# A change to a kernel

A Trainium2 kernel in Tile. Each change is traced through the code before it is run; then its result is given, and at the end why.

## The inputs

From the reference program:

~~~python
kernel_name = 'mk_seq_postln_d1_jaxref_r8_f17f9a'
_drawn_inputs = setup_inputs
def setup_inputs(seed: int=0):
    np.random.seed(seed)
    _w = jnp.asarray
    def _L0_attn_setup():
        import jax, jax.numpy as jnp
        import numpy as np
        H, KV, HD, HID = (32, 8, 128, 512)
        THETA, FACTOR, HI_FF, LO_FF, ORIG_MAX = (500000.0, 8.0, 4.0, 1.0, 1024)
        def _llama3_inv_freq():
            inv = 1.0 / THETA ** (np.arange(0, HD, 2, dtype=np.float64) / HD)
            wavelen = 2.0 * np.pi / inv
            low_wl = ORIG_MAX / LO_FF
            high_wl = ORIG_MAX / HI_FF
            smooth = (ORIG_MAX / wavelen - LO_FF) / (HI_FF - LO_FF)
            scaled = np.where(wavelen > low_wl, inv / FACTOR, inv)
            mid = (wavelen <= low_wl) & (wavelen >= high_wl)
            scaled = np.where(mid, (1 - smooth) * inv / FACTOR + smooth * inv, scaled)
            return scaled.astype(np.float32)
        def _rope_cos_sin(T):
            inv = _llama3_inv_freq()
            pos = np.arange(T, dtype=np.float32)
            freqs = pos[:, None] * inv[None, :]
            emb = np.concatenate([freqs, freqs], axis=-1)
            return (jnp.asarray(np.cos(emb)), jnp.asarray(np.sin(emb)))
        def _rotate_half(x):
            x1, x2 = jnp.split(x, 2, axis=-1)
            return jnp.concatenate([-x2, x1], axis=-1)
        key = jax.random.key(seed)
        ks = jax.random.split(key, 5)
        s = 1.0 / np.sqrt(HID)
        return {'x': jax.random.normal(ks[0], (1, 256, HID), jnp.float32), 'wq': jax.random.normal(ks[1], (HID, H * HD), jnp.float32) * s, 'wk': jax.random.normal(ks[2], (HID, KV * HD), jnp.float32) * s, 'wv': jax.random.normal(ks[3], (HID, KV * HD), jnp.float32) * s, 'wo': jax.random.normal(ks[4], (H * HD, HID), jnp.float32) * s}
    _L0_attn_in = _L0_attn_setup()
    def _L0_ffn_setup():
        import jax, jax.numpy as jnp
        import numpy as np
        RMS_EPS = 1e-05
        key = jax.random.key(seed)
        k1, k2, k3, k4 = jax.random.split(key, 4)
        B, S, H, I = (1, 256, 512, 1792)
        x = jax.random.normal(k1, (B, S, H), dtype=jnp.float32)
        ln_w = jnp.ones((H,), dtype=jnp.float32)
        gate_w = jax.random.normal(k2, (I, H), dtype=jnp.float32) * 0.02
        up_w = jax.random.normal(k3, (I, H), dtype=jnp.float32) * 0.02
        down_w = jax.random.normal(k4, (H, I), dtype=jnp.float32) * 0.02
        return {'x': x, 'ln_w': ln_w, 'gate_w': gate_w, 'up_w': up_w, 'down_w': down_w}
    _L0_ffn_in = _L0_ffn_setup()
    _d = {'L0_attn_x': _L0_attn_in['x'], 'L0_attn_wq': _L0_attn_in['wq'], 'L0_attn_wk': _L0_attn_in['wk'], 'L0_attn_wv': _L0_attn_in['wv'], 'L0_attn_wo': _L0_attn_in['wo'], 'L0_ffn_ln_w': _L0_ffn_in['ln_w'], 'L0_ffn_gate_w': _L0_ffn_in['gate_w'], 'L0_ffn_up_w': _L0_ffn_in['up_w'], 'L0_ffn_down_w': _L0_ffn_in['down_w']}
    _x0 = _d['L0_attn_x']
    _d['L0_attn_x'] = jax.random.normal(jax.random.fold_in(jax.random.key(seed), 1), (1, 1024, 512), dtype=_x0.dtype)
    del _x0
    return _d
def setup_inputs(seed=0):
    import zlib
    import numpy as np
    out = dict(_drawn_inputs(seed))
    spreads = {'L0_ffn_ln_w': (1.0, 0.2)}
    factors = {}
    for name, (base, spread) in spreads.items():
        noise = np.random.default_rng([zlib.crc32(name.encode()), seed]).standard_normal(out[name].shape)
        drawn = base * np.exp(spread * noise) if base else spread * noise
        out[name] = jnp.asarray(drawn.astype(out[name].dtype))
    for name, factor in factors.items():
        out[name] = (out[name] * factor).astype(out[name].dtype)
    return out
~~~

## The kernel

This version passes the check below.

~~~python
import math
from contextlib import ExitStack
import concourse.bass as bass
import concourse.tile as tile
from concourse import mybir
from concourse._compat import with_exitstack
from concourse.masks import make_identity
F32 = mybir.dt.float32
AF = mybir.ActivationFunctionType
ALU = mybir.AluOpType
AX = mybir.AxisListType
PSUM = bass.MemoryType.PSUM
P = 128
T = 1024
HID = 512
HEADS = 32
KV = 8
HD = 128
REP = HEADS // KV
INNER = 1792
NT = T // P
NC = HID // P
NI = INNER // P
W = 512
Q = 32
B = P // Q
EPS = 1e-5
MASKED = -3.0e38
@with_exitstack
def kernel_body(
    ctx: ExitStack,
    tc: tile.TileContext,
    x: bass.AP,
    wq: bass.AP,
    wk: bass.AP,
    wv: bass.AP,
    wo: bass.AP,
    ln_w: bass.AP,
    gate_t: bass.AP,
    up_t: bass.AP,
    down_t: bass.AP,
    rope_cos: bass.AP,
    rope_sin: bass.AP,
    out: bass.AP,
):
    nc = tc.nc
    scale = 1.0 / math.sqrt(HD)
    const = ctx.enter_context(tc.tile_pool(name="const", bufs=1))
    keep = ctx.enter_context(tc.tile_pool(name="keep", bufs=1))
    wp = ctx.enter_context(tc.tile_pool(name="wp", bufs=4))
    small = ctx.enter_context(tc.tile_pool(name="small", bufs=8))
    ps_s = ctx.enter_context(tc.tile_pool(name="ps_s", bufs=2, space=PSUM))
    ps_m = ctx.enter_context(tc.tile_pool(name="ps_m", bufs=4, space=PSUM))
    def pair(name):
        return ps_s.tile([P, 2 * W], F32, tag="pair", name=name)
    def mbank(name):
        return ps_m.tile([P, W], F32, tag="mbank", name=name)
    def stat(tag, name):
        return small.tile([P, 1], F32, tag=tag, name=name)
    def weight(name, src):
        rows, cols = src.shape
        t = wp.tile([P, 4, W], F32, tag="w", name=name)
        nc.sync.dma_start(
            t[:, : rows // P, :cols], src.rearrange("(c p) f -> p c f", p=P)
        )
        return t
    res = [keep.tile([P, HID], F32, tag=f"res{i}", name=f"res{i}") for i in range(NT)]
    for i in range(NT):
        nc.sync.dma_start(res[i], x[i * P : (i + 1) * P, :])
    ident = const.tile([P, P], F32, tag="ident", name="ident")
    make_identity(nc, ident)
    mask = const.tile([P, Q], F32, tag="mask", name="mask")
    nc.gpsimd.memset(mask, 0.0)
    for h in range(REP):
        nc.gpsimd.affine_select(
            mask[h * Q : (h + 1) * Q, :],
            mask[h * Q : (h + 1) * Q, :],
            pattern=[[-1, Q]],
            base=0,
            channel_multiplier=1,
            compare_op=ALU.is_ge,
            fill=MASKED,
        )
    eps = const.tile([P, 1], F32, tag="eps", name="eps")
    nc.gpsimd.memset(eps, EPS)
    lnw = const.tile([P, NC], F32, tag="lnw", name="lnw")
    with ExitStack() as att:
        ap = att.enter_context(tc.tile_pool(name="ap", bufs=1))
        pp = att.enter_context(tc.tile_pool(name="pp", bufs=3))
        xp = att.enter_context(tc.tile_pool(name="xp", bufs=1))
        yp = att.enter_context(tc.tile_pool(name="yp", bufs=3))
        op = att.enter_context(tc.tile_pool(name="op", bufs=2))
        cos = ap.tile([P, T], F32, tag="cos", name="cos")
        sin = ap.tile([P, T], F32, tag="sin", name="sin")
        xT = ap.tile([P, NC, T], F32, tag="xT", name="xT")
        def group_weights(g):
            wk_g = ap.tile([P, NC, HD], F32, tag="wk", name=f"wk{g}")
            nc.sync.dma_start(
                wk_g,
                wk[:, g * HD : (g + 1) * HD].rearrange("(c p) f -> p c f", p=P),
            )
            cols = slice(g * REP * HD, (g + 1) * REP * HD)
            return wk_g, weight(f"wq{g}", wq[:, cols]), weight(f"wo{g}", wo[cols, :])
        wv_h = weight("wv0", wv[:, :W])
        loaded = group_weights(0)
        nc.sync.dma_start(cos, rope_cos)
        nc.sync.dma_start(sin, rope_sin)
        nc.sync.dma_start(lnw, ln_w.rearrange("(c p) -> p c", p=P))
        for i in range(NT):
            pt = mbank(f"xt_ps{i}").rearrange("p (c t) -> p c t", c=NC)
            for c in range(NC):
                nc.tensor.transpose(pt[:, c, :], res[i][:, c * P : (c + 1) * P], ident)
            nc.vector.tensor_copy(xT[:, :, i * P : (i + 1) * P], pt)
        def values(h, w):
            v = ap.tile([P, NT, W], F32, tag="v", name=f"v{h}")
            for j in range(NT):
                pv = mbank(f"v_ps{h}_{j}")
                for c in range(NC):
                    nc.tensor.matmul(
                        pv,
                        lhsT=xT[:, c, j * P : (j + 1) * P],
                        rhs=w[:, c, :],
                        start=(c == 0),
                        stop=(c == NC - 1),
                    )
                nc.scalar.copy(v[:, j, :], pv)
            return v
        def project(dst, w, cols, name):
            for h in range(T // W):
                ts = slice(h * W, (h + 1) * W)
                ps = mbank(f"{name}_ps{h}")
                for c in range(NC):
                    nc.tensor.matmul(
                        ps,
                        lhsT=w[:, c, cols],
                        rhs=xT[:, c, ts],
                        start=(c == 0),
                        stop=(c == NC - 1),
                    )
                a = op.tile([P, W], F32, tag="rope_a", name=f"{name}_a{h}")
                b = op.tile([P, W], F32, tag="rope_b", name=f"{name}_b{h}")
                nc.vector.tensor_tensor(a, ps, cos[:, ts], ALU.mult)
                nc.vector.tensor_tensor(b[:64, :], ps[64:, :], sin[64:, ts], ALU.mult)
                nc.vector.tensor_tensor(b[64:, :], ps[:64, :], sin[:64, ts], ALU.mult)
                nc.gpsimd.tensor_tensor(dst(h, a), dst(h, a, a), dst(h, a, b), ALU.add)
        def keys_at(kT):
            def at(h, _, src=None):
                return kT[:, h * W : (h + 1) * W] if src is None else src
            return at
        def queries_at(qT, head):
            def at(h, _, src=None):
                if src is None:
                    n = W // Q
                    return qT[:, h * n : (h + 1) * n, head, :]
                return src.rearrange("p (n q) -> p n q", q=Q)
            return at
        def scores(g, t, qT, kT, x):
            n = (t + 1) * Q
            u = f"{g}_{t}"
            s = pair(f"s{u}")
            for k0 in range(0, n, W):
                k1 = min(n, k0 + W)
                nc.tensor.matmul(
                    s[:, k0:k1],
                    lhsT=qT[:, t, :, :].rearrange("p h q -> p (h q)"),
                    rhs=kT[:, k0:k1],
                    start=True,
                    stop=True,
                )
            nc.vector.tensor_tensor(s[:, t * Q : n], s[:, t * Q : n], mask, ALU.add)
            nmax = stat("nmax", f"nmax{u}")
            nc.vector.tensor_reduce(nmax, s[:, :n], AX.X, ALU.max, negate=True)
            p = pp.tile([P, T], F32, tag="p", name=f"p{u}")
            total = stat("total", f"total{u}")
            nc.scalar.activation(p[:, :n], s[:, :n], AF.Exp, bias=nmax, accum_out=total)
            share = stat("share", f"share{u}")
            nc.vector.reciprocal(share, total)
            nc.gpsimd.tensor_scalar(
                p[:, :n], p[:, :n], share, 1.0, ALU.mult, ALU.mult
            )
            nc.vector.transpose(
                x[:, : t + 1, t % B, :],
                p[:, :n].rearrange("p (b k) -> p b k", k=Q),
            )
        def gather(g, i, x):
            y = yp.tile([P, NT, REP, P], F32, tag="y", name=f"y{g}_{i}")
            for h in range(REP):
                for b in range(B):
                    nc.sync.dma_start(
                        y[b * Q : (b + 1) * Q, : i + 1, h, :],
                        x[h * Q : (h + 1) * Q, b : B * (i + 1) : B, :, :].rearrange(
                            "p j t q -> p j (t q)"
                        ),
                    )
            return y
        def values_steps(g, i, y):
            u = f"{g}_{i}"
            bank = []
            oT = op.tile([P, REP, P], F32, tag="oT", name=f"oT{u}")
            col = (g % 4) * HD
            def weigh(j):
                if j == 0:
                    bank.append(mbank(f"o{u}"))
                o = bank[0]
                nc.tensor.matmul(
                    o,
                    lhsT=vs[g // 4][:, j, col : col + HD],
                    rhs=y[:, j, :, :].rearrange("p h q -> p (h q)"),
                    start=(j == 0),
                    stop=(j == i),
                )
                if j == i:
                    nc.scalar.copy(oT.rearrange("p h q -> p (h q)"), o)
            return [lambda j=j: weigh(j) for j in range(i + 1)], oT
        def project_out(g, i, oT, wo_g):
            y = mbank(f"y{g}_{i}")
            for h in range(REP):
                nc.tensor.matmul(
                    y,
                    lhsT=oT[:, h, :],
                    rhs=wo_g[:, h, :],
                    start=(h == 0),
                    stop=(h == REP - 1),
                )
            nc.vector.tensor_tensor(res[i], y, res[i], ALU.add)
        vs = {0: values(0, wv_h)}
        steps, after, ready = [], None, None
        for g in range(KV):
            wk_g, wq_g, wo_g = loaded
            nc.gpsimd.tensor_scalar(wk_g, wk_g, scale, 1.0, ALU.mult, ALU.mult)
            kT = ap.tile([P, T], F32, tag="kT", name=f"kT{g}")
            project(keys_at(kT), wk_g, slice(0, HD), f"k{g}")
            qT = ap.tile([P, T // Q, REP, Q], F32, tag="qT", name=f"qT{g}")
            for h in range(REP):
                project(queries_at(qT, h), wq_g, slice(h * HD, (h + 1) * HD), f"q{g}_{h}")
            if g + 1 == KV // 2:
                wv_h = weight("wv1", wv[:, W:])
            if g + 1 < KV:
                loaded = group_weights(g + 1)
            for i in range(NT):
                if g == KV // 2 and i == 1:
                    vs[1] = values(1, wv_h)
                x = xp.tile([P, T // Q, B, Q], F32, tag="x", name=f"x{g}_{i}")
                for b in range(1, B):
                    nc.gpsimd.memset(x[:, i * B + b, :b, :], 0.0)
                for b in range(B):
                    scores(g, i * B + b, qT, kT, x)
                    if b == 0 and ready is not None:
                        project_out(*ready)
                        ready = None
                    if b:
                        for step in steps[
                            (b - 1) * len(steps) // 3 : b * len(steps) // 3
                        ]:
                            step()
                ready = after
                y = gather(g, i, x)
                steps, oT = values_steps(g, i, y)
                after = (g, i, oT, wo_g)
        if ready is not None:
            project_out(*ready)
        for step in steps:
            step()
        project_out(*after)
    with ExitStack() as ffn:
        fp = ffn.enter_context(tc.tile_pool(name="fp", bufs=1))
        gp = ffn.enter_context(tc.tile_pool(name="gp", bufs=3))
        nT = fp.tile([P, NC, T], F32, tag="nT", name="nT")
        hT = fp.tile([P, NI, T], F32, tag="hT", name="hT")
        def statistics(i, name):
            parts = small.tile([P, 6], F32, tag="bn", name=f"{name}_bn{i}")
            nc.vector.bn_stats(parts, res[i])
            mv = small.tile([P, 2], F32, tag="mv", name=f"{name}_mv{i}")
            nc.vector.bn_aggr(mv, parts)
            return mv
        def rstd(var, factor, name):
            r = stat("rstd", name)
            nc.scalar.activation(r, var, AF.Sqrt, bias=eps, scale=factor)
            nc.vector.reciprocal(r, r)
            return r
        for i in range(NT):
            mv = statistics(i, "ln1")
            r = rstd(mv[:, 1:2], 1.0, f"ln1_r{i}")
            nc.vector.tensor_scalar(
                res[i], res[i], mv[:, 0:1], r, ALU.subtract, ALU.mult
            )
            sq = gp.tile([P, HID], F32, tag="sq", name=f"sq{i}")
            total = stat("total", f"sqsum{i}")
            nc.scalar.activation(sq, res[i], AF.Square, accum_out=total)
            r = rstd(total, 1.0 / HID, f"rms_r{i}")
            n = gp.tile([P, HID], F32, tag="n", name=f"n{i}")
            nc.vector.tensor_scalar(n, res[i], r, None, ALU.mult)
            pt = mbank(f"nt_ps{i}").rearrange("p (c t) -> p c t", c=NC)
            for c in range(NC):
                nc.tensor.transpose(pt[:, c, :], n[:, c * P : (c + 1) * P], ident)
            for c in range(NC):
                nc.vector.tensor_scalar(
                    nT[:, c, i * P : (i + 1) * P],
                    pt[:, c, :],
                    lnw[:, c : c + 1],
                    None,
                    ALU.mult,
                )
        for i0 in range(0, INNER, W):
            i1 = min(INNER, i0 + W)
            wg = weight(f"wg{i0}", gate_t[:, i0:i1])
            wu = weight(f"wu{i0}", up_t[:, i0:i1])
            for m in range(i0 // P, i1 // P):
                cols = slice(m * P - i0, (m + 1) * P - i0)
                for h in range(T // W):
                    ts = slice(h * W, (h + 1) * W)
                    gu = pair(f"gu{m}_{h}")
                    for k, w in enumerate((wg, wu)):
                        for c in range(NC):
                            nc.tensor.matmul(
                                gu[:, k * W : (k + 1) * W],
                                lhsT=w[:, c, cols],
                                rhs=nT[:, c, ts],
                                start=(c == 0),
                                stop=(c == NC - 1),
                            )
                    s = gp.tile([P, W], F32, tag="silu", name=f"silu{m}_{h}")
                    nc.scalar.activation(s, gu[:, :W], AF.Silu)
                    nc.vector.tensor_tensor(hT[:, m, ts], gu[:, W:], s, ALU.mult)
        wd = [
            weight(f"wd{i0}", down_t[i0 : min(INNER, i0 + W), :])
            for i0 in range(0, INNER, W)
        ]
        for i in range(NT):
            y = mbank(f"f{i}")
            for m in range(NI):
                nc.tensor.matmul(
                    y,
                    lhsT=hT[:, m, i * P : (i + 1) * P],
                    rhs=wd[m // 4][:, m % 4, :],
                    start=(m == 0),
                    stop=(m == NI - 1),
                )
            nc.vector.tensor_tensor(res[i], y, res[i], ALU.add)
            mv = statistics(i, "ln2")
            r = rstd(mv[:, 1:2], 1.0, f"ln2_r{i}")
            o = gp.tile([P, HID], F32, tag="o", name=f"o{i}")
            nc.vector.tensor_scalar(o, res[i], mv[:, 0:1], r, ALU.subtract, ALU.mult)
            nc.sync.dma_start(out[i * P : (i + 1) * P, :], o)
def _rope_tables():
    import numpy as np
    theta, factor, hi_ff, lo_ff, orig_max = 500000.0, 8.0, 4.0, 1.0, 1024
    inv = 1.0 / theta ** (np.arange(0, HD, 2, dtype=np.float64) / HD)
    wavelen = 2.0 * np.pi / inv
    low_wl = orig_max / lo_ff
    high_wl = orig_max / hi_ff
    smooth = (orig_max / wavelen - lo_ff) / (hi_ff - lo_ff)
    scaled = np.where(wavelen > low_wl, inv / factor, inv)
    mid = (wavelen <= low_wl) & (wavelen >= high_wl)
    scaled = np.where(mid, (1 - smooth) * inv / factor + smooth * inv, scaled)
    freqs = np.arange(T, dtype=np.float32)[:, None] * scaled.astype(np.float32)[None, :]
    cos, sin = np.cos(freqs).T, np.sin(freqs).T
    return (
        np.ascontiguousarray(np.concatenate([cos, cos])),
        np.ascontiguousarray(np.concatenate([sin, -sin])),
    )
def kernel(**inputs):
    import numpy as np
    from concourse import bacc
    from concourse.bass_utils import run_bass_kernel_spmd
    given = {k: np.asarray(a) for k, a in inputs.items()}
    cos, sin = _rope_tables()
    arrays = {
        "x": given["L0_attn_x"].reshape(T, HID),
        "wq": given["L0_attn_wq"],
        "wk": given["L0_attn_wk"],
        "wv": given["L0_attn_wv"],
        "wo": given["L0_attn_wo"],
        "ln_w": given["L0_ffn_ln_w"],
        "gate_t": given["L0_ffn_gate_w"].T,
        "up_t": given["L0_ffn_up_w"].T,
        "down_t": given["L0_ffn_down_w"].T,
        "rope_cos": cos,
        "rope_sin": sin,
    }
    arrays = {k: np.ascontiguousarray(a) for k, a in arrays.items()}
    nc = bacc.Bacc("TRN2", target_bir_lowering=False, num_devices=1)
    args = [
        nc.dram_tensor(k, a.shape, mybir.dt.from_np(a.dtype), kind="ExternalInput").ap()
        for k, a in arrays.items()
    ]
    out = nc.dram_tensor("out", (T, HID), F32, kind="ExternalOutput").ap()
    with tile.TileContext(nc) as tc:
        kernel_body(tc, *args, out)
    r = run_bass_kernel_spmd(nc, [arrays], core_ids=[0])
    return r.results[0]["out"].reshape(1, T, HID)
~~~

## The check

Each version is built for the chip and then run in the instruction-level simulator with its race detector on. The run must end, and the outputs must be finite and agree with the reference within bounds. A version can fail by a data race, a semaphore race, a deadlock, NaN or inf, wrong values, a read of memory that it has not written, or a refusal by the build. The simulator fills memory that was never written with NaN and refuses most reads of bytes that still belong to an earlier tile. Tile gives a tile its slot at its first write; tiles of one tag take their slots in the order in which the code first writes them, while other ready work may be reordered; a deadlock over slots is found when the kernel is built.

## Change 1, to the kernel above

~~~diff
--- before.py
+++ after.py
@@ -24,6 +24,9 @@
 W = 512
 Q = 32
 B = P // Q
+VW = 2 * HD
+LAG = 2
+WB = 3
 EPS = 1e-5
 MASKED = -3.0e38
 @with_exitstack
@@ -47,7 +50,7 @@
     scale = 1.0 / math.sqrt(HD)
     const = ctx.enter_context(tc.tile_pool(name="const", bufs=1))
     keep = ctx.enter_context(tc.tile_pool(name="keep", bufs=1))
-    wp = ctx.enter_context(tc.tile_pool(name="wp", bufs=4))
+    wp = ctx.enter_context(tc.tile_pool(name="wp", bufs=WB))
     small = ctx.enter_context(tc.tile_pool(name="small", bufs=8))
     ps_s = ctx.enter_context(tc.tile_pool(name="ps_s", bufs=2, space=PSUM))
     ps_m = ctx.enter_context(tc.tile_pool(name="ps_m", bufs=4, space=PSUM))
@@ -57,9 +60,9 @@
         return ps_m.tile([P, W], F32, tag="mbank", name=name)
     def stat(tag, name):
         return small.tile([P, 1], F32, tag=tag, name=name)
-    def weight(name, src):
+    def weight(name, src, pool=wp):
         rows, cols = src.shape
-        t = wp.tile([P, 4, W], F32, tag="w", name=name)
+        t = pool.tile([P, 4, W], F32, tag="w", name=name)
         nc.sync.dma_start(
             t[:, : rows // P, :cols], src.rearrange("(c p) f -> p c f", p=P)
         )
@@ -87,12 +90,19 @@
     with ExitStack() as att:
         ap = att.enter_context(tc.tile_pool(name="ap", bufs=1))
         pp = att.enter_context(tc.tile_pool(name="pp", bufs=3))
-        xp = att.enter_context(tc.tile_pool(name="xp", bufs=1))
+        xp = att.enter_context(tc.tile_pool(name="xp", bufs=2))
         yp = att.enter_context(tc.tile_pool(name="yp", bufs=3))
         op = att.enter_context(tc.tile_pool(name="op", bufs=2))
         cos = ap.tile([P, T], F32, tag="cos", name="cos")
         sin = ap.tile([P, T], F32, tag="sin", name="sin")
         xT = ap.tile([P, NC, T], F32, tag="xT", name="xT")
+        def value_weights(h):
+            wv_h = ap.tile([P, NC, VW], F32, tag="wv", name=f"wv{h}")
+            nc.sync.dma_start(
+                wv_h,
+                wv[:, h * VW : (h + 1) * VW].rearrange("(c p) f -> p c f", p=P),
+            )
+            return wv_h
         def group_weights(g):
             wk_g = ap.tile([P, NC, HD], F32, tag="wk", name=f"wk{g}")
             nc.sync.dma_start(
@@ -101,7 +111,7 @@
             )
             cols = slice(g * REP * HD, (g + 1) * REP * HD)
             return wk_g, weight(f"wq{g}", wq[:, cols]), weight(f"wo{g}", wo[cols, :])
-        wv_h = weight("wv0", wv[:, :W])
+        wv_h = value_weights(0)
         loaded = group_weights(0)
         nc.sync.dma_start(cos, rope_cos)
         nc.sync.dma_start(sin, rope_sin)
@@ -112,9 +122,9 @@
                 nc.tensor.transpose(pt[:, c, :], res[i][:, c * P : (c + 1) * P], ident)
             nc.vector.tensor_copy(xT[:, :, i * P : (i + 1) * P], pt)
         def values(h, w):
-            v = ap.tile([P, NT, W], F32, tag="v", name=f"v{h}")
+            v = ap.tile([P, NT, VW], F32, tag="v", name=f"v{h}")
             for j in range(NT):
-                pv = mbank(f"v_ps{h}_{j}")
+                pv = mbank(f"v_ps{h}_{j}")[:, :VW]
                 for c in range(NC):
                     nc.tensor.matmul(
                         pv,
@@ -197,14 +207,14 @@
             u = f"{g}_{i}"
             bank = []
             oT = op.tile([P, REP, P], F32, tag="oT", name=f"oT{u}")
-            col = (g % 4) * HD
+            col = (g % 2) * HD
             def weigh(j):
                 if j == 0:
                     bank.append(mbank(f"o{u}"))
                 o = bank[0]
                 nc.tensor.matmul(
                     o,
-                    lhsT=vs[g // 4][:, j, col : col + HD],
+                    lhsT=vs[g // 2][:, j, col : col + HD],
                     rhs=y[:, j, :, :].rearrange("p h q -> p (h q)"),
                     start=(j == 0),
                     stop=(j == i),
@@ -224,7 +234,11 @@
                 )
             nc.vector.tensor_tensor(res[i], y, res[i], ALU.add)
         vs = {0: values(0, wv_h)}
-        steps, after, ready = [], None, None
+        pending, ready = [], None
+        def finish_one():
+            g, i, y, wo_g = pending.pop(0)
+            steps, oT = values_steps(g, i, y)
+            return steps, (g, i, oT, wo_g)
         for g in range(KV):
             wk_g, wq_g, wo_g = loaded
             nc.gpsimd.tensor_scalar(wk_g, wk_g, scale, 1.0, ALU.mult, ALU.mult)
@@ -233,38 +247,38 @@
             qT = ap.tile([P, T // Q, REP, Q], F32, tag="qT", name=f"qT{g}")
             for h in range(REP):
                 project(queries_at(qT, h), wq_g, slice(h * HD, (h + 1) * HD), f"q{g}_{h}")
-            if g + 1 == KV // 2:
-                wv_h = weight("wv1", wv[:, W:])
+            if g % 2:
+                wv_h = value_weights(g // 2 + 1) if g + 1 < KV else None
             if g + 1 < KV:
                 loaded = group_weights(g + 1)
             for i in range(NT):
-                if g == KV // 2 and i == 1:
-                    vs[1] = values(1, wv_h)
+                if g and g % 2 == 0 and i == LAG:
+                    vs[g // 2] = values(g // 2, wv_h)
                 x = xp.tile([P, T // Q, B, Q], F32, tag="x", name=f"x{g}_{i}")
                 for b in range(1, B):
                     nc.gpsimd.memset(x[:, i * B + b, :b, :], 0.0)
+                steps, after = finish_one() if len(pending) == LAG else ([], None)
                 for b in range(B):
                     scores(g, i * B + b, qT, kT, x)
                     if b == 0 and ready is not None:
                         project_out(*ready)
-                        ready = None
                     if b:
                         for step in steps[
                             (b - 1) * len(steps) // 3 : b * len(steps) // 3
                         ]:
                             step()
                 ready = after
-                y = gather(g, i, x)
-                steps, oT = values_steps(g, i, y)
-                after = (g, i, oT, wo_g)
-        if ready is not None:
+                pending.append((g, i, gather(g, i, x), wo_g))
+        while pending:
             project_out(*ready)
-        for step in steps:
-            step()
-        project_out(*after)
+            steps, ready = finish_one()
+            for step in steps:
+                step()
+        project_out(*ready)
     with ExitStack() as ffn:
         fp = ffn.enter_context(tc.tile_pool(name="fp", bufs=1))
         gp = ffn.enter_context(tc.tile_pool(name="gp", bufs=3))
+        fw = ffn.enter_context(tc.tile_pool(name="fw", bufs=6))
         nT = fp.tile([P, NC, T], F32, tag="nT", name="nT")
         hT = fp.tile([P, NI, T], F32, tag="hT", name="hT")
         def statistics(i, name):
@@ -303,8 +317,8 @@
                 )
         for i0 in range(0, INNER, W):
             i1 = min(INNER, i0 + W)
-            wg = weight(f"wg{i0}", gate_t[:, i0:i1])
-            wu = weight(f"wu{i0}", up_t[:, i0:i1])
+            wg = weight(f"wg{i0}", gate_t[:, i0:i1], fw if i0 else wp)
+            wu = weight(f"wu{i0}", up_t[:, i0:i1], fw if i0 else wp)
             for m in range(i0 // P, i1 // P):
                 cols = slice(m * P - i0, (m + 1) * P - i0)
                 for h in range(T // W):
@@ -323,7 +337,7 @@
                     nc.scalar.activation(s, gu[:, :W], AF.Silu)
                     nc.vector.tensor_tensor(hT[:, m, ts], gu[:, W:], s, ALU.mult)
         wd = [
-            weight(f"wd{i0}", down_t[i0 : min(INNER, i0 + W), :])
+            weight(f"wd{i0}", down_t[i0 : min(INNER, i0 + W), :], fw)
             for i0 in range(0, INNER, W)
         ]
         for i in range(NT):
~~~

### Trace

1. Hunks in order.
   - New constants: VW=256, LAG=2, WB=3.
   - `wp` goes from 4 to 3 slots of tag "w" (8192 B each).
   - `weight` gains `pool=wp`.
   - `xp` goes from 1 to 2 slots of 16384 B.
   - `value_weights` adds tag "wv" in `ap`, one slot, [P,4,256]. `wv_h` now comes from it.
   - Tile `v` shrinks to [P,8,256], and `pv` is a 256-column slice of a bank.
   - `values_steps` indexes `g % 2` and `vs[g // 2]`.
   - `pending` and `finish_one` replace the one-block delay.
   - The group loop reloads `wv_h` at odd g and rebuilds `v` at even g with i == LAG. The tail becomes a while loop.
   - The FFN adds pool `fw`, 6 slots, for six gate/up tiles and four down tiles.

2. SBUF in attention, bytes per partition, entries padded to 32.
   - const: 512+128+32+32 = 704. keep: 8·2048 = 16384. wp: 3·8192 = 24576.
   - small: six tags·8·32 = 1536.
   - ap: cos 4096, sin 4096, xT 16384, wk 2048, wv 4096, v 8192, kT 4096, qT 16384, sum 59392.
   - pp: 12288. xp: 32768. yp: 49152. op: 3·2048·2 = 12288.
   - Total 209088. The Trainium skill's SBUF page gives 224 KiB active less 16 KiB of descriptor scratch, about 208 KiB = 212992. That leaves about 3,800 bytes, tight but inside.

3. SBUF in the FFN: 704+16384+24576+1536, plus nT 16384 and hT 57344, plus gp 4·2048·3 = 24576, plus fw 49152, gives 190656. This fits. PSUM is unchanged: pair 2·2 banks plus mbank 4 banks = 8.

4. Value columns. `wv[:, h * VW : (h + 1) * VW]` with h=1 is columns 256–511, heads 2 and 3. Groups 2 and 3 use `vs[1]` with col 0 and 128. Group 7 uses `vs[3]`, col 128, i.e. column 896. The matmul has 256 output columns and `rhs=w[:, c, :]` has 256. The ScalarE copy writes `v[:, j, :]`, also 256. All shapes agree.

5. Does `wv_h` hold the right h when `values` runs? g=1 loads h=1, and g=2 keeps it since `if g % 2` is false. At g=2, i=2, `values(1, wv_h)` reads it. g=3 loads h=2 and g=5 loads h=3. g=7 sets None, and no `values` call follows. The single "wv" slot is refilled a whole group after its reader was emitted, so its release never depends on later work.

6. Is `vs[g // 2]` present before use, and is the old `v` finished with? Entering g=2, pending is [(1,6),(1,7)] and ready is (1,5). i=0 pops (1,6). i=1 pops (1,7) and runs its 8 steps in slices 0:2, 2:5, 5:8, all of them. i=2 first runs `values(1)`, whose copies wait for the matmuls of (1,7) already emitted, then pops (2,0), which needs `vs[1]`. LAG matches the switch exactly, so one slot of "v" neither deadlocks nor serves stale heads.

7. First trips at g=0. i=0 and i=1 have fewer than two pending, so steps is [] and after None. i=2 pops (0,0), whose single step falls in slice 0:1 at b=3, and then ready=(0,0). i=3 calls `project_out(0,0)` at b=0. Removing `ready = None` could invite a double call, but the b==0 guard runs once per i and `ready = after` overwrites it.

8. The tail. After g=7, i=7, ready=(7,5) and pending=[(7,6),(7,7)]. The loop projects (7,5), computes (7,6), projects (7,6) and computes (7,7); the last line projects (7,7). All 64 blocks are added to `res` exactly once.

9. Tag "y", 3 slots. At g=0, i=3 the live tiles are y1 (being consumed), y2 and the new y3. y3 takes the slot of y0, whose steps were emitted at i=2. Two later ones stay pending with one being consumed, so three suffice. `oT` is written at the end of one trip and read in the next; two slots hold.

10. Tag "x", two slots. x(g,i) waits on `gather(g,i-2)`, which was emitted earlier. Coverage: for block iB+b, sub-blocks below b come from the memset and sub-blocks b..3 from the transposes of t ≥ iB+b; blocks below iB are written by all four. The gather reads blocks 0 to 4(i+1)-1, all written.

11. Tag "w", three slots. wq0, wo0 and wq1 fill them, and wo1 takes wq0's slot after the q projections of g=0. In g=1 after projections, wq2 takes wq1's slot. wo2 then finds wo0 and wq2 and wo1 live, and must wait for `project_out(0,7)`, emitted at g=1, i=2. Can that wait close a cycle?

12. `project_out(0,7)` needs oT(0,7), y(0,7) and wo0, all independent of wo2. Suppose the wo2 load sat ahead of `gather(1,0)` on the sync queue. x(1,2) would stall, but the PE work before `project_out(0,7)` includes only the scores matmul of t=8. That matmul needs the pair bank of t=6, freed by its Exp. The Exp needs a "p" slot freed by the transpose of t=3 into x(1,0), which takes x(0,6)'s slot, and t=6 itself lies in x(1,1), taking x(0,7)'s. Both were gathered earlier. So the matmuls releasing wo0 proceed even in that worst order. wo1 is first needed at i=3 of g=1, already loaded. wo2 arrives well before g=2, and the pattern repeats each group.

13. Bank order: the eight `v_ps` banks at i=2 cycle through four slots. Their copies wait only on (g-1,7) steps, whose bank comes earlier in tag order. The y bank of (g-1,7) comes after them and blocks nothing earlier. No accumulation group is split, since each tile owns its bank.

14. FFN weights. i0=0 uses `wp`, where wo7 holds one slot and wg0 and wu0 take the other two. The next three chunks fill exactly six `fw` slots. wd0 to wd3 replace the first four (the 512 and 1024 chunks), whose matmuls are emitted before the final product. All four wd tiles stay live in six slots. The last wd has 256 rows, so `t[:, :2]` is written, and m=12,13 read indices 0,1. `fw` overlays released attention bytes just as `fp` does, its first writes depending on the released tiles, which Tile tracks.

15. New names and operands: no new engine operation kinds appear; `pv` is a float32 PSUM slice written by PE and read by ScalarE, legal for both. The sum order into `res[i]` is unchanged across g.

16. Weighing: no fault was found. The riskiest new access is the refill of the single "v" slot at `i == LAG`, closed by `finish_one() if len(pending) == LAG`, which drains (g-1,7) at i=1. Residual doubt lies in the margin of about 3,800 bytes and the three-slot weight wait. The forecast is that this version passes.

Verdict before the run: it passes the check (chance of passing: 90 in 100).

### Result

The version passed the check. It also gave the right result on a Trainium2 chip.

## Why change 1 passed

A near version deadlocked:

~~~text
DeadlockException: Deadlock detected!
Tile wd1536_7315 (needed by I-7316, InstDMACopy from kernel.py::66) is waiting for a slot of tag 'w' of pool 'wp' (bufs=3); all of that tag's slots are held by wd0_7309, wd1024_7313, wd512_7311.
Tile f4_7421 (needed by I-7422, InstMatmult from kernel.py::345) is waiting for a slot of tag 'mbank' of pool 'ps_m' (bufs=4); all of that tag's slots are held by f0_7317, f1_7343, f2_7369, f3_7395.
If the tiles on a line above must be live at the same time, raise bufs= for their tag or give some of them another tag.
  line 401, in kernel: with tile.TileContext(nc) as tc:
~~~

From that version to this one:

~~~diff
--- before.py
+++ after.py
@@ -61,7 +61,7 @@
     def stat(tag, name):
         return small.tile([P, 1], F32, tag=tag, name=name)
-    def weight(name, src):
+    def weight(name, src, pool=wp):
         rows, cols = src.shape
-        t = wp.tile([P, 4, W], F32, tag="w", name=name)
+        t = pool.tile([P, 4, W], F32, tag="w", name=name)
         nc.sync.dma_start(
             t[:, : rows // P, :cols], src.rearrange("(c p) f -> p c f", p=P)
@@ -279,4 +279,5 @@
         fp = ffn.enter_context(tc.tile_pool(name="fp", bufs=1))
         gp = ffn.enter_context(tc.tile_pool(name="gp", bufs=3))
+        fw = ffn.enter_context(tc.tile_pool(name="fw", bufs=6))
         nT = fp.tile([P, NC, T], F32, tag="nT", name="nT")
         hT = fp.tile([P, NI, T], F32, tag="hT", name="hT")
@@ -317,6 +318,6 @@
         for i0 in range(0, INNER, W):
             i1 = min(INNER, i0 + W)
-            wg = weight(f"wg{i0}", gate_t[:, i0:i1])
-            wu = weight(f"wu{i0}", up_t[:, i0:i1])
+            wg = weight(f"wg{i0}", gate_t[:, i0:i1], fw if i0 else wp)
+            wu = weight(f"wu{i0}", up_t[:, i0:i1], fw if i0 else wp)
             for m in range(i0 // P, i1 // P):
                 cols = slice(m * P - i0, (m + 1) * P - i0)
@@ -337,5 +338,5 @@
                     nc.vector.tensor_tensor(hT[:, m, ts], gu[:, W:], s, ALU.mult)
         wd = [
-            weight(f"wd{i0}", down_t[i0 : min(INNER, i0 + W), :])
+            weight(f"wd{i0}", down_t[i0 : min(INNER, i0 + W), :], fw)
             for i0 in range(0, INNER, W)
         ]
~~~

The place most easily broken is the list `wd`. It loads four down tiles before the last loop, and every `f{i}` sums over `m` in `range(NI)`, 14 steps, with `rhs=wd[m // 4][:, m % 4, :]`. Steps 12 and 13 read `wd[3]`, and every one of the 8 row tiles rereads `wd[0]` to `wd[2]`, so all four must be live at once. `WB = 3` leaves `wp` one slot short. What keeps this version right is the argument `fw` in the `wd` list, passed through `pool.tile(...)` to a pool with `bufs=6`.

In the near version `wd` came from `wp`. The message says that `wd1536` waits for tag 'w' of `wp`, held by `wd0`, `wd512` and `wd1024`. Their release needs the later row tiles, while `f4` waits for a bank held by `f0` to `f3`; likely those four sums wait in turn for `wd1536`, their last two steps. That is the cycle. The kernel before the change drew `wd` from `wp` too, and `bufs=4` there gave exactly four slots.

The deciding rule, that tiles live together need as many slots as there are tiles, comes from the message and from the code's counts.

The trace in hindsight. The forecast was right. Step 14 decided it: "All four wd tiles stay live in six slots".
- Step 5, "refilled a whole group after its reader was emitted": true of `wv1` only. `wv2` and `wv3` follow their reader by six trips, i=2 to 7, plus the next projections.
- Step 12, "includes only the scores matmul of t=8": true of trip i=2. Earlier PE work also holds the scores of t=0 to 7, the steps of (0,6) and (0,7), and two output projections.
- Step 13, "copies wait only on (g-1,7) steps": each also waits for its own four matmuls, which read `wv_h`.

None changes the outcome. The pass settles the margin of about 3,800 bytes and the three-slot wait at build, the doubts left in step 16.

To carry over. When a change lowers `bufs` of a shared weight pool, count for every user of that tag, later phases included, how many tiles a loop rereads together, and check that the pool each one now draws from has that many slots.
